# A change to a kernel

A Trainium2 kernel in Tile for eight cores. Each change is traced through the code before it is run; then its result is given, and at the end why.

## The inputs

From the reference program:

~~~python
kernel_name = 'mk_decoder_postln_d1_seqx_r8_197fe4'
~~~

The reference program's inputs, by name, type and shape, before any split over the cores:

~~~text
x: bfloat16 [16, 56, 256]
ctx_1024: bfloat16 [16, 1500, 128]
L0_attn_Wq: bfloat16 [16, 256, 16]
L0_attn_bq: bfloat16 [16, 16]
L0_attn_Wk: bfloat16 [16, 256, 16]
L0_attn_bk: bfloat16 [16, 16]
L0_attn_Wv: bfloat16 [16, 256, 16]
L0_attn_bv: bfloat16 [16, 16]
L0_attn_Wo: bfloat16 [256, 256]
L0_attn_bo: bfloat16 [256]
L0_xattn_Wq: bfloat16 [256, 2048]
L0_xattn_Wk: bfloat16 [128, 2048]
L0_xattn_Wv: bfloat16 [128, 2048]
L0_xattn_Wo: bfloat16 [2048, 256]
L0_xattn_gq: bfloat16 [128]
L0_xattn_gk: bfloat16 [128]
L0_ffn_proj1: bfloat16 [1024, 256]
L0_ffn_proj1_bias: bfloat16 [1024]
L0_ffn_proj2: bfloat16 [256, 1024]
L0_ffn_proj2_bias: bfloat16 [256]
L0_ffn_gate_w: bfloat16 [256, 8]
~~~

## The kernel

This version passes the check below. Lines that stand in the diff are not repeated here, as marked.

~~~python
# ... lines 1 to 3 stand in the diff
from concourse import mybir
F32 = mybir.dt.float32
BF16 = mybir.dt.bfloat16
AF = mybir.ActivationFunctionType
OP = mybir.AluOpType
AX = mybir.AxisListType
H = 16
# ... lines 11 to 16 stand in the diff
    return {
# ... lines 18 to 39 stand in the diff
        wq = wt("wq", [128, 2, H * 128])
        wo = wt("wo", [128, H, 256])
        p1n = wt("p1n", [128, 8, 256])
        p2n = wt("p2n", [128, 2, 1024])
        sq_w = wt("sq_w", [128, H, 2, 16])
        sk_w = wt("sk_w", [128, H, 2, 16])
# ... lines 46 to 146 stand in the diff
                        qk_ps[:, 2 * i + m, :],
# ... lines 148 to 307 stand in the diff
            if k == 1:
                act.copy(dst, c_ps[:, :, 0:125])
            else:
                dve.tensor_copy(dst, c_ps[:, :, 0:125])
# ... lines 312 to 329 stand in the diff
                for t in range(4):
                    pe.matmul(
                        ss_ps[:, blk, t, h : h + 1],
                        lhsT=sqs[h][:, 125 * t : 125 * t + 128],
                        rhs=ones[:, 0:1],
                        start=True,
# ... lines 336 to 342 stand in the diff
                    rhs=ctxT[:, blk, 0:503],
                    start=True,
                    stop=True,
                )
                sq = S.tile([128, 504], BF16, name="sq", tag="sq", bufs=10)
                if h % 5 in (1, 3):
                    kc = S.tile([128, 504], BF16, name="kc", tag="kc", bufs=4)
                    dve.tensor_copy(kc[:, 0:503], k_ps[:, 0:503])
                    pool.tensor_mul(sq[:, 0:503], kc[:, 0:503], kc[:, 0:503])
# ... lines 352 to 362 stand in the diff
                epsk[:],
            )
            yield
        def attend(blk, av):
            b = blk // 3
            def weighted(tt, pr):
                for i in range(7):
                    w_ = pr[0:125, 128 * i : 128 * i + 128]
                    if i < 6:
                        parts = [(av[i // 3], 129 * (i % 3), 0, 129)]
                    else:
                        parts = [(av[0], 387, 0, 125), (av[1], 387, 125, 129)]
                    for a_, at, lo, hi in parts:
                        pe.matmul(
                            a_[:, at : at + hi - lo],
                            lhsT=w_,
                            rhs=ctxn[0:125, b, tt, lo:hi],
                            start=(tt == 0 and i % 3 == 0 and i < 6),
                            stop=(tt == 11),
                            skip_group_check=True,
                        )
            last = None
            for t in range(4):
# ... lines 386 to 392 stand in the diff
                        rhs=qp[:, b, 8 * g : 8 * g + 8, :],
                        start=True,
                        stop=True,
                    )
                    dve.tensor_mul(
                        sc[:, 8 * g : 8 * g + 8],
                        s_ps[:],
                        rk[:, blk, t, 8 * g : 8 * g + 8].unsqueeze(2).to_broadcast([128, 8, Q]),
                    )
                pr = S.tile([128, H * Q], BF16, name="pr", tag="pr", bufs=4)
                act.activation(pr[:], sc[:].rearrange("p a b -> p (a b)"), AF.Exp)
                if last is not None:
                    weighted(*last)
                last = (tt, pr)
                yield
            weighted(*last)
            yield
        def values(b, av):
            p0 = 64 * b
            rows_ = slice(p0, p0 + Q)
            an = S.tile([128, 7, 128], BF16, name="an", tag="an")
            rd = S.tile([128, 7], F32, name="rd", tag="rd", bufs=2)
            v = [a_[:, 0:387].rearrange("p (n c) -> p n c", c=129) for a_ in av]
            for k in range(2):
                dve.reciprocal(rd[:, 3 * k : 3 * k + 3], v[k][:, :, 128])
            dve.reciprocal(rd[:, 6:7], av[1][:, 390:391])
            for k in range(2):
                dve.tensor_mul(
                    an[:, 3 * k : 3 * k + 3, :],
                    v[k][:, :, 0:128],
                    rd[:, 3 * k : 3 * k + 3].unsqueeze(2).to_broadcast([128, 3, 128]),
# ... lines 424 to 439 stand in the diff
                        ot_ps[:, i, :],
                        lhsT=wv[:, 128 * h : 128 * h + 128],
                        rhs=aT[:, Q * h : Q * h + Q],
                        start=True,
                        stop=True,
                    )
                if g == 0:
# ... lines 447 to 473 stand in the diff
                    )
                    for c in range(2):
                        pe.matmul(
                            h_ps[:, i, :],
                            lhsT=p1T[:, c, 128 * j : 128 * j + 128],
                            rhs=x2T[:, c, :],
                            start=False,
# ... lines 481 to 518 stand in the diff
        values(1, av2)
        ffn()
        every = wt("every", [128, 8, 256])
        with tc.collective(replica_groups=GROUP, shared_outs=[every[:]], sems=1) as cc:
            (recv,) = cc.sems
            cc.remote_dma_broadcast_einops(every[:], final[:], remote_sem=recv, repeat="R p f -> S p R f")
            cc.wait_inc(recv, 16, acquire=[every[:]])
        o4 = out.rearrange("(r b) i e -> b i r e", b=NB)
        for b in range(NB):
            nc.sync.dma_start(o4[b], every[64 * b : 64 * b + Q])
~~~

## The check

Each version is built for the chip and then run in the instruction-level simulator with its race detector on. The run must end, and the outputs must be finite and agree with the reference within bounds. A version can fail by a data race, a semaphore race, a deadlock, NaN or inf, wrong values, a read of memory that it has not written, or a refusal by the build. The simulator fills memory that was never written with NaN and refuses most reads of bytes that still belong to an earlier tile. Tile gives a tile its slot at its first write; tiles of one tag take their slots in the order in which the code first writes them, while other ready work may be reordered; a deadlock over slots is found when the kernel is built.

## Change 1, to the kernel above

~~~diff
--- before.py
+++ after.py
@@ -1,3 +1,4 @@
+import ml_dtypes
 import numpy as np
 import concourse.bass as bass
 import concourse.tile as tile
@@ -11,6 +12,7 @@
 Q = 56
 KV = 1500
 NB = 2
+NEG = -3.0e38
 ROWS = ("core_a", "core_b", "hbm")
 GROUP = [list(range(8))]
 def input_shard_spec():
@@ -18,22 +20,37 @@
         "x": (ROWS, None, None),
         "ctx_1024": (ROWS, None, None),
     }
+def tables():
+    p = np.arange(128)
+    ident = np.eye(128)
+    causal = np.where((np.arange(64)[None, :] <= (p % 64)[:, None]) & (np.arange(64)[None, :] < Q), 0.0, NEG)
+    odd = ((p // 16) % 2)[:, None] == np.arange(2)[None, :]
+    half = (p // 64)[:, None] == np.arange(2)[None, :]
+    return np.concatenate([ident, causal, odd, half], axis=1).astype(ml_dtypes.bfloat16)
 def kernel(tc: tile.TileContext, ins: dict, outs: list) -> None:
     nc = tc.nc
     ins = {k: v[tuple(slice(None) for _ in v.shape)] for k, v in ins.items()}
     out = outs[0][:, :, :]
-    pe, act, dve, pool = nc.tensor, nc.scalar, nc.vector, nc.gpsimd
-    ident_d = nc.inline_tensor(np.eye(128, dtype=np.float32))
+    pe, act, dve, pool, sp = nc.tensor, nc.scalar, nc.vector, nc.gpsimd, nc.sync
+    tab_d = nc.inline_tensor(tables())
     with (
-        nc.allow_low_precision(reason="0/1 tables"),
+        nc.allow_low_precision(reason="bf16 operands, fp32 sums"),
         tc.sbuf_pool(name="w", bufs=1) as W,
         tc.sbuf_pool(name="work", bufs=2) as S,
-        tc.psum_pool(name="kp", bufs=5) as KP,
+        tc.psum_pool(name="kp", bufs=3) as KP,
+        tc.psum_pool(name="xp", bufs=2) as XP,
         tc.psum_pool(name="av", bufs=2) as AV,
         tc.psum_pool(name="ss", bufs=1) as SSP,
     ):
         def wt(name, shape, dt=BF16):
             return W.tile(shape, dt, name=name)
+        def kp(name, shape, dt=F32):
+            return KP.tile(shape, dt, name=name, tag="kp")
+        def xp(name, shape, dt=F32):
+            return XP.tile(shape, dt, name=name, tag="xp")
+        def avp(name, shape, dt=F32):
+            return AV.tile(shape, dt, name=name, tag="av")
+        tab = wt("tab", [128, 196])
         ctxn = wt("ctxn", [128, NB, 12, 130])
         wk = wt("wk", [128, H * 128])
         wv = wt("wv", [128, H * 128])
@@ -46,101 +63,88 @@
         sv_w = wt("sv_w", [128, H, 2, 16])
         so_w = wt("so_w", [128, 2, 256])
         x_in = wt("x_in", [128, 256])
-        bqkv = wt("bqkv", [128, 3, 2])
-        gg = wt("gg", [128, 2])
-        rows = wt("rows", [1, 256 + 1024 + 256])
-        act.preload_act_table_set("natural_log_exp_and_others")
+        names = ("L0_attn_bq", "L0_attn_bk", "L0_attn_bv", "L0_attn_bo", "L0_xattn_gq", "L0_xattn_gk",
+                 "L0_ffn_proj1_bias", "L0_ffn_proj2_bias")
+        sizes = (256, 256, 256, 256, 128, 128, 1024, 256)
+        row = {n: wt("r_" + n, [1, s]) for n, s in zip(names, sizes)}
         dve.memset(x_in[:], 0.0)
         cx = [ins["ctx_1024"][b].rearrange("(p t) c -> p t c", t=12) for b in range(NB)]
         def ld_ctx(eng, b, k):
             eng.dma_start(ctxn[0:125, b, 4 * k : 4 * k + 4, 0:128], cx[b][:, 4 * k : 4 * k + 4, :])
-        def ld_row(eng, nm, a, n):
-            eng.dma_start(rows[:, a : a + n], ins[nm].rearrange("(o e) -> o e", o=1))
-        sp = nc.sync
-        ld_ctx(sp, 0, 0)
-        sp.dma_start(wk[:, 0:1024], ins["L0_xattn_Wk"][:, 0:1024])
         for b in range(NB):
-            act.dma_start(x_in[64 * b : 64 * b + Q, :], ins["x"][b])
-        for w_, nm, eng in (
-            (sq_w, "L0_attn_Wq", act),
-            (sk_w, "L0_attn_Wk", pool),
-            (sv_w, "L0_attn_Wv", pool),
-        ):
-            eng.dma_start(w_[:], ins[nm].rearrange("h (p j) d -> p h j d", j=2))
+            sp.dma_start(x_in[64 * b : 64 * b + Q, :], ins["x"][b])
+        act.dma_start(tab[:], tab_d[:, :])
+        for w_, nm in ((sq_w, "L0_attn_Wq"), (sk_w, "L0_attn_Wk")):
+            sp.dma_start(w_[:], ins[nm].rearrange("h (p j) d -> p h j d", j=2))
+        ld_ctx(act, 0, 0)
+        act.dma_start(wk[:, 0:1024], ins["L0_xattn_Wk"][:, 0:1024])
+        act.preload_act_table_set("natural_log_exp_and_others")
+        sp.dma_start(sv_w[:], ins["L0_attn_Wv"].rearrange("h (p j) d -> p h j d", j=2))
+        sp.dma_start(wk[:, 1024:2048], ins["L0_xattn_Wk"][:, 1024:2048])
+        for nm in names:
+            n = ins[nm]
+            pool.dma_start(row[nm][:], (n.rearrange("h d -> (h d)") if len(n.shape) == 2 else n).rearrange("(o e) -> o e", o=1))
         ld_ctx(sp, 0, 1)
-        sp.dma_start(wk[:, 1024:2048], ins["L0_xattn_Wk"][:, 1024:2048])
-        for i, nm in enumerate(("L0_attn_bq", "L0_attn_bk", "L0_attn_bv")):
-            pool.dma_start(
-                bqkv[:, i, :], ins[nm].rearrange("h d -> (h d)").rearrange("(c p) -> p c", p=128)
-            )
+        sp.dma_start(so_w[:], ins["L0_attn_Wo"].rearrange("(c p) e -> p c e", p=128))
         ld_ctx(sp, 0, 2)
-        sp.dma_start(so_w[:], ins["L0_attn_Wo"].rearrange("(c p) e -> p c e", p=128))
-        sp.dma_start(wq[:], ins["L0_xattn_Wq"].rearrange("(c p) n -> p c n", p=128))
-        ld_row(pool, "L0_attn_bo", 0, 256)
-        pool.dma_start(gg[:, 0:1], ins["L0_xattn_gq"].rearrange("(p o) -> p o", o=1))
-        pool.dma_start(gg[:, 1:2], ins["L0_xattn_gk"].rearrange("(p o) -> p o", o=1))
+        wq_d = ins["L0_xattn_Wq"].rearrange("(c p) n -> p c n", p=128)
         for k in range(3):
             ld_ctx(sp, 1, k)
-        ld_row(pool, "L0_ffn_proj1_bias", 256, 1024)
-        ld_row(pool, "L0_ffn_proj2_bias", 1280, 256)
+            if k < 2:
+                sp.dma_start(wq[:, :, 1024 * k : 1024 * k + 1024], wq_d[:, :, 1024 * k : 1024 * k + 1024])
         sp.dma_start(p1n[:], ins["L0_ffn_proj1"].rearrange("(j p) e -> p j e", p=128))
         sp.dma_start(p2n[:], ins["L0_ffn_proj2"].rearrange("(c p) n -> p c n", p=128))
         sp.dma_start(wv[:], ins["L0_xattn_Wv"])
         sp.dma_start(wo[:], ins["L0_xattn_Wo"].rearrange("(h p) e -> p h e", p=128))
-        def band(t, n, width):
-            pool.memset(t, 1.0)
-            for base, cm, st in ((0, 1, -width), (width - 1, -1, width)):
-                pool.affine_select(
-                    out=t, in_=t, pattern=[[st, n]], compare_op=OP.is_ge, fill=0.0, base=base, channel_multiplier=cm
-                )
-        ident = wt("ident", [128, 128])
-        band(ident[:], 128, 1)
+        ident = tab[:, 0:128]
+        causal = tab[:, 128:192]
+        odd = tab[:, 192:194]
+        half = tab[:, 194:196]
         ones = wt("ones", [128, 128])
         dve.memset(ones[:], 1.0)
-        bd8 = wt("bd8", [128, 8])
-        band(bd8[:], 8, 16)
-        bd2 = wt("bd2", [112, 2])
-        band(bd2[:], 2, 56)
-        mask = wt("mask", [128, Q], F32)
-        pool.memset(mask[:], 0.0)
-        for b in range(NB):
-            pool.affine_select(
-                out=mask[64 * b : 64 * b + 64, :],
-                in_=mask[64 * b : 64 * b + 64, :],
-                pattern=[[-1, Q]],
-                compare_op=OP.is_ge,
-                fill=-3.0e38,
-                base=0,
-                channel_multiplier=1,
+        epsk = wt("epsk", [128, 1], F32)
+        dve.memset(epsk[:], 128.0e-5)
+        eps1 = wt("eps1", [128, 1], F32)
+        dve.memset(eps1[:], 1.0e-5)
+        pool.memset(ctxn[:, :, :, 128:130], 1.0)
+        ctxT = wt("ctxT", [128, 6, 504])
+        pool.memset(ctxT[:, :, 500:504], 0.0)
+        x2 = wt("x2", [128, 256])
+        dve.memset(x2[:], 0.0)
+        def rsqrt(dst, src, bias, scale=1.0):
+            tmp = S.tile([128, int(np.prod(dst.shape[1:]))], F32, name="ln_tmp", tag="ln_tmp")
+            act.activation(tmp[:], src, AF.Ln, bias=bias, scale=scale)
+            act.activation(dst, tmp[:], AF.Exp, scale=-0.5)
+        def layernorm(r, dst, p0, n):
+            sl = slice(p0, p0 + n)
+            st = S.tile([128, 6], F32, name="st", tag="st")
+            mv = S.tile([128, 2], F32, name="mv", tag="mv")
+            lt = S.tile([128, 1], F32, name="lt", tag="lt")
+            rstd = S.tile([128, 1], F32, name="rstd", tag="rstd")
+            dve.bn_stats(st[sl], r)
+            dve.bn_aggr(mv[sl], st[sl])
+            act.activation(lt[sl], mv[sl, 1:2], AF.Ln, bias=eps1[sl])
+            act.activation(rstd[sl], lt[sl], AF.Exp, scale=-0.5)
+            dve.tensor_scalar(dst, r, mv[sl, 0:1], rstd[sl], op0=OP.subtract, op1=OP.mult)
+        tp = xp("tp", [128, 2, 128], BF16)
+        for c in range(2):
+            pe.transpose(tp[:, c, :], x_in[:].rearrange("t (p j) -> t j p", j=2)[:, c, :], ident)
+        xT = wt("xT", [128, 2, 128])
+        dve.tensor_copy(xT[:], tp[:])
+        s_ps = [avp(f"s_ps{m}", [128, 8, 64]) for m in range(2)]
+        for m in range(2):
+            pe.matmul(
+                s_ps[m][:],
+                lhsT=ident,
+                rhs=causal.unsqueeze(1).to_broadcast([128, 8, 64]),
+                start=True,
+                stop=False,
+                skip_group_check=True,
             )
-        epsk = wt("epsk", [128, 1], F32)
-        dve.memset(epsk[:], 128.0 * 1e-5)
-        eps1 = wt("eps1", [128, 1], F32)
-        dve.memset(eps1[:], 1e-5)
-        g2 = wt("g2", [128, 1], F32)
-        dve.tensor_mul(g2[:], gg[:, 0:1], gg[:, 1:2])
-        bf = wt("bf", [128, 3, 2], F32)
-        dve.tensor_copy(bf[:], bqkv[:])
-        for b in range(NB):
-            pool.memset(ctxn[0:125, b, :, 128:129], 1.0)
-        x2b = wt("x2b", [128, 256])
-        pool.memset(x2b[:], 0.0)
-        x2 = wt("x2", [128, 256], F32)
-        pool.memset(x2[:], 0.0)
-        def rsqrt(dst, src, bias, scale=1.0, pre=None):
-            tmp = S.tile([dst.shape[0], int(np.prod(dst.shape[1:]))], F32, name="ln_tmp", tag="ln_tmp")
-            t = tmp[:]
-            act.activation(t, src, AF.Ln, bias=bias, scale=scale)
-            act.activation(dst, t, AF.Exp, scale=-0.5)
-        xT = wt("xT", [128, 2, 128])
-        tp = KP.tile([128, 2, 128], BF16, name="tp", tag="kp")
-        for c in range(2):
-            pe.transpose(tp[:, c, :], x_in[:].rearrange("t (p j) -> t j p", j=2)[:, c, :], ident[:])
-        dve.tensor_copy(xT[:], tp[:])
-        qk_ps = KP.tile([128, 4, 128], F32, name="qk_ps", tag="kp")
-        for i, raw in enumerate((sq_w, sk_w)):
+        qk_ps = xp("qk_ps", [128, 4, 128])
+        for i, (raw, nm) in enumerate(((sq_w, "L0_attn_bq"), (sk_w, "L0_attn_bk"))):
             w_ = wt(f"qkw{i}", [128, 2, H, 16])
-            dve.tensor_copy(w_[:], raw[:].rearrange("p h j d -> p j h d"))
+            (dve.tensor_copy if i else act.copy)(w_[:], raw[:].rearrange("p h j d -> p j h d"))
             for m in range(2):
                 for c in range(2):
                     pe.matmul(
@@ -148,160 +152,163 @@
                         lhsT=w_[:, c, 8 * m : 8 * m + 8, :],
                         rhs=xT[:, c, :],
                         start=(c == 0),
-                        stop=(c == 1),
-                    )
-        qT = wt("qT", [128, 2, 128])
-        kT = wt("kT", [128, 2, 128])
-        for m in range(2):
-            dve.tensor_scalar(qT[:, m, :], qk_ps[:, m, :], bf[:, 0, m : m + 1], 0.25, op0=OP.add, op1=OP.mult)
-            dve.tensor_scalar(kT[:, m, :], qk_ps[:, 2 + m, :], bf[:, 1, m : m + 1], None, op0=OP.add)
-        kbd = wt("kbd", [128, 2, NB, 8, Q])
-        for m in range(2):
-            for b in range(NB):
-                pool.tensor_mul(
-                    kbd[:, m, b],
-                    kT[:, m, 64 * b : 64 * b + Q].unsqueeze(1).to_broadcast([128, 8, Q]),
-                    bd8[:].unsqueeze(2).to_broadcast([128, 8, Q]),
-                )
-        vbd = []
-        for b in range(NB):
-            v_ps = KP.tile([112, 256], F32, name="v_ps", tag="kp")
-            for c in range(2):
-                xd = S.tile([128, 2, Q], BF16, name="xd", tag="xd", bufs=4)
-                pool.tensor_copy(
-                    xd[:], xT[:, c, 64 * b : 64 * b + Q].unsqueeze(1).to_broadcast([128, 2, Q])
-                )
-                pe.matmul(v_ps[:], lhsT=xd[:], rhs=sv_w[:, :, c, :], start=(c == 0), stop=(c == 1))
-            vb = wt(f"vbd{b}", [112, 8, 2, 16])
-            dve.tensor_mul(
-                vb[:],
-                v_ps[:].rearrange("p (g r d) -> p g r d", g=8, r=2),
-                bd2[:].unsqueeze(1).unsqueeze(3).to_broadcast([112, 8, 2, 16]),
-            )
-            vbd.append(vb)
-        s_sb = wt("s_sb", [128, H, Q], F32)
-        for m in range(2):
-            s_ps = KP.tile([128, 8, Q], F32, name="s_ps", tag="kp")
-            for b in range(NB):
+                        stop=False,
+                    )
                 pe.matmul(
-                    s_ps[64 * b : 64 * b + 64],
-                    lhsT=qT[:, m, 64 * b : 64 * b + 64],
-                    rhs=kbd[:, m, b],
-                    start=True,
+                    qk_ps[:, 2 * i + m, :],
+                    lhsT=row[nm][:, 128 * m : 128 * m + 128],
+                    rhs=ones[0:1, :],
+                    start=False,
                     stop=True,
                 )
-            dve.tensor_add(
-                s_sb[:, 8 * m : 8 * m + 8, :],
-                s_ps[:],
-                mask[:].unsqueeze(1).to_broadcast([128, 8, Q]),
+        qT = wt("qT", [128, 2, 128])
+        act.activation(qT[:], qk_ps[:, 0:2, :], AF.Copy, scale=0.25)
+        kbd = wt("kbd", [128, 2, NB, 2, 64])
+        for m in range(2):
+            dve.tensor_mul(
+                kbd[:, m],
+                qk_ps[:, 2 + m, :].rearrange("p (b k) -> p b k", b=NB).unsqueeze(2).to_broadcast([128, NB, 2, 64]),
+                odd.unsqueeze(1).unsqueeze(3).to_broadcast([128, NB, 2, 64]),
             )
-        mx = wt("mx", [128, H], F32)
-        dve.tensor_reduce(mx[:], s_sb[:], axis=AX.X, op=OP.max)
-        pool.tensor_sub(s_sb[:], s_sb[:], mx[:].unsqueeze(2).to_broadcast([128, H, Q]))
-        prob = wt("prob", [128, H, Q])
-        act.activation(prob[:], s_sb[:], AF.Exp)
-        sm = wt("sm", [128, H], F32)
-        dve.tensor_reduce(sm[:], prob[:], axis=AX.X, op=OP.add)
-        rs = wt("rs", [128, H], F32)
-        dve.reciprocal(rs[:], sm[:])
-        pt_ps = KP.tile([112, 8, 128], BF16, name="pt_ps", tag="kp")
-        for g in range(8):
-            pe.transpose(pt_ps[:, g, :], prob[:, 2 * g : 2 * g + 2, :], ident[:])
-        pT = wt("pTs", [112, 8, 128])
-        act.copy(pT[:], pt_ps[:])
-        y_ps = KP.tile([128, 256], F32, name="y_ps", tag="kp")
+        v_ps = xp("v_ps", [128, NB, 256])
         for b in range(NB):
-            for g in range(8):
+            for r in range(2):
+                for c in range(2):
+                    pe.matmul(
+                        v_ps[64 * r : 64 * r + 64, b, :],
+                        lhsT=xT[:, c, 64 * b : 64 * b + 64],
+                        rhs=sv_w[:, :, c, :],
+                        start=(c == 0),
+                        stop=False,
+                    )
                 pe.matmul(
-                    y_ps[64 * b : 64 * b + 64, 32 * g : 32 * g + 32],
-                    lhsT=pT[:, g, 64 * b : 64 * b + 64],
-                    rhs=vbd[b][:, g],
-                    start=True,
+                    v_ps[64 * r : 64 * r + 64, b, :],
+                    lhsT=ones[0:1, 0:64],
+                    rhs=row["L0_attn_bv"][:],
+                    start=False,
                     stop=True,
                 )
-        y = wt("y", [128, H, 16])
+        vbd = wt("vbd", [128, NB, 8, 34])
+        pool.tensor_copy(
+            vbd[:, :, :, 32:34].rearrange("p b g r -> p (b g) r"),
+            half.unsqueeze(1).to_broadcast([128, 16, 2]),
+        )
         dve.tensor_mul(
-            y[:], y_ps[:].rearrange("p (h d) -> p h d", h=H), rs[:].unsqueeze(2).to_broadcast([128, H, 16])
+            vbd[:, :, :, 0:32].rearrange("p b g (r d) -> p (b g) r d", r=2),
+            v_ps[:].rearrange("p b (g r d) -> p (b g) r d", g=8, r=2),
+            half.unsqueeze(1).unsqueeze(3).to_broadcast([128, 16, 2, 16]),
         )
-        yt_ps = KP.tile([128, 2, 128], BF16, name="yt_ps", tag="kp")
+        y_ps = xp("y_ps", [128, 8, 34])
+        for m in range(2):
+            for g in range(4):
+                for b in range(NB):
+                    pe.matmul(
+                        s_ps[m][64 * b : 64 * b + 64, 2 * g : 2 * g + 2, :],
+                        lhsT=qT[32 * g : 32 * g + 32, m, 64 * b : 64 * b + 64],
+                        rhs=kbd[32 * g : 32 * g + 32, m, b],
+                        start=False,
+                        stop=True,
+                        skip_group_check=True,
+                    )
+            mx = S.tile([128, 8], F32, name="mx", tag="mx")
+            dve.tensor_reduce(mx[:], s_ps[m][:], axis=AX.X, op=OP.max)
+            s_sb = S.tile([128, 8, 64], F32, name="s_sb", tag="s_sb")
+            dve.tensor_sub(s_sb[:], s_ps[m][:], mx[:].unsqueeze(2).to_broadcast([128, 8, 64]))
+            prob = S.tile([128, 8, 64], BF16, name="prob", tag="prob")
+            act.activation(prob[:], s_sb[:], AF.Exp)
+            pt_ps = avp("pt_ps", [128, 4, 128], BF16)
+            for g in range(4):
+                pe.transpose(pt_ps[:, g, :], prob[:, 2 * g : 2 * g + 2, :], ident)
+            pT = S.tile([128, 4, 128], BF16, name="pT", tag="pT")
+            act.copy(pT[:], pt_ps[:])
+            for g in range(4):
+                for b in range(NB):
+                    pe.matmul(
+                        y_ps[64 * b : 64 * b + 64, 4 * m + g, :],
+                        lhsT=pT[:, g, 64 * b : 64 * b + 64],
+                        rhs=vbd[:, b, 4 * m + g, :],
+                        start=True,
+                        stop=True,
+                    )
+        rs = wt("rs", [128, 8, 2], F32)
+        dve.reciprocal(rs[:], y_ps[:, :, 32:34])
+        y = wt("y", [128, 8, 2, 16])
+        dve.tensor_mul(
+            y[:],
+            y_ps[:, :, 0:32].rearrange("p g (r d) -> p g r d", r=2),
+            rs[:].unsqueeze(3).to_broadcast([128, 8, 2, 16]),
+        )
+        yt_ps = avp("yt_ps", [128, 2, 128], BF16)
+        for m in range(2):
+            pe.transpose(yt_ps[:, m, :], y[:, 4 * m : 4 * m + 4], ident)
         yT = wt("yT", [128, 2, 128])
+        dve.tensor_copy(yT[:], yt_ps[:])
+        o_ps = xp("o_ps", [128, 256])
+        pe.matmul(o_ps[:], lhsT=ident, rhs=x_in[:], start=True, stop=False)
+        pe.matmul(o_ps[:], lhsT=ones[0:1, :], rhs=row["L0_attn_bo"][:], start=False, stop=False)
         for m in range(2):
-            pe.transpose(yt_ps[:, m, :], y[:, 8 * m : 8 * m + 8, :], ident[:])
-        for m in range(2):
-            dve.tensor_scalar(yT[:, m, :], yt_ps[:, m, :], bf[:, 2, m : m + 1], None, op0=OP.add)
-        o_ps = KP.tile([128, 256], F32, name="o_ps", tag="kp")
-        for m in range(2):
-            pe.matmul(o_ps[:], lhsT=yT[:, m, :], rhs=so_w[:, m, :], start=(m == 0), stop=False)
-        pe.matmul(o_ps[:], lhsT=ones[0:1, :], rhs=rows[:, 0:256], start=False, stop=True)
-        def layernorm(r, dst, p0, n):
-            st = S.tile([128, 6], F32, name="st", tag="st")
-            mv = S.tile([128, 2], F32, name="mv", tag="mv")
-            rstd = S.tile([128, 1], F32, name="rstd", tag="rstd")
-            sl = slice(p0, p0 + n)
-            dve.bn_stats(st[sl], r)
-            dve.bn_aggr(mv[sl], st[sl])
-            lt = S.tile([128, 1], F32, name="lt", tag="lt")
-            act.activation(lt[sl], mv[sl, 1:2], AF.Ln, bias=eps1[sl])
-            act.activation(rstd[sl], lt[sl], AF.Exp, scale=-0.5)
-            dve.tensor_scalar(dst, r, mv[sl, 0:1], rstd[sl], op0=OP.subtract, op1=OP.mult)
-        r1 = wt("r1", [128, 256], F32)
-        dve.tensor_add(r1[:], o_ps[:], x_in[:])
-        x1 = wt("x1", [128, 256], F32)
-        layernorm(r1[:], x1[:], 0, 128)
-        x1b = wt("x1b", [128, 256])
-        pool.tensor_copy(x1b[:], x1[:])
-        x1t_ps = KP.tile([128, 2, 128], BF16, name="x1t_ps", tag="kp")
+            pe.matmul(o_ps[:], lhsT=yT[:, m, :], rhs=so_w[:, m, :], start=False, stop=(m == 1))
+        x1 = wt("x1", [128, 256])
+        layernorm(o_ps[:], x1[:], 0, 128)
+        x1t_ps = avp("x1t_ps", [128, 2, 128], BF16)
         for c in range(2):
-            pe.transpose(x1t_ps[:, c, :], x1b[:, 128 * c : 128 * c + 128], ident[:])
-        x1T = wt("x1T", [128, 2, NB, Q])
-        for c in range(2):
-            dve.tensor_copy(
-                x1T[:, c], x1t_ps[:, c, :].rearrange("p (b q) -> p b q", b=NB)[:, :, 0:Q]
-            )
+            pe.transpose(x1t_ps[:, c, :], x1[:, 128 * c : 128 * c + 128], ident)
+        x1T = wt("x1T", [128, 2, 128])
+        dve.tensor_copy(x1T[:], x1t_ps[:])
+        g2r = wt("g2r", [1, 128], F32)
+        g2b = wt("g2b", [1, 128])
+        dve.tensor_mul(g2r[:], row["L0_xattn_gq"][:], row["L0_xattn_gk"][:])
+        g2_ps = kp("g2_ps", [128, 1])
+        one32 = wt("one32", [1, 1], F32)
+        dve.memset(one32[:], 1.0)
+        pe.matmul(g2_ps[:], lhsT=g2r[:], rhs=one32[:], start=True, stop=True)
+        g2 = wt("g2", [128, 1], F32)
+        dve.tensor_copy(g2[:], g2_ps[:])
         wkT = wt("wkT", [128, H, 128])
         for g in range(2):
-            t_ps = KP.tile([128, 8, 128], BF16, name="t_ps", tag="kp")
+            t_ps = kp("t_ps", [128, 8, 128], BF16)
             for i in range(8):
                 h = 8 * g + i
-                pe.transpose(t_ps[:, i, :], wk[:, 128 * h : 128 * h + 128], ident[:])
-            dve.tensor_copy(wkT[:, 8 * g : 8 * g + 8, :], t_ps[:])
+                pe.transpose(t_ps[:, i, :], wk[:, 128 * h : 128 * h + 128], ident)
+            act.activation(
+                wkT[:, 8 * g : 8 * g + 8, :].rearrange("p a b -> p (a b)"),
+                t_ps[:].rearrange("p a b -> p (a b)"),
+                AF.Copy,
+                scale=g2[:],
+            )
         qp = wt("qp", [128, NB, H, Q])
-        for g in range(4):
-            q_ps = KP.tile([128, 4, NB * Q], F32, name="q_ps", tag="kp")
-            for i in range(4):
-                h = 4 * g + i
+        def queries(b, g, ps):
+            q_ps = ps("q_ps", [128, 8, Q])
+            for i in range(8):
+                h = 8 * g + i
                 for c in range(2):
                     pe.matmul(
                         q_ps[:, i, :],
                         lhsT=wq[:, c, 128 * h : 128 * h + 128],
-                        rhs=x1T[:, c],
+                        rhs=x1T[:, c, 64 * b : 64 * b + Q],
                         start=(c == 0),
                         stop=(c == 1),
                     )
-            qs = S.tile([128, 4 * NB * Q], BF16, name="qs", tag="qs")
-            act.activation(qs[:], q_ps[:].rearrange("p a b -> p (a b)"), AF.Square)
-            m_ps = KP.tile([128, 4 * NB * Q], F32, name="m_ps", tag="kp")
+            qs = S.tile([128, 8, Q], BF16, name="qs", tag="qs")
+            act.activation(qs[:], q_ps[:], AF.Square)
+            qr = S.tile([128, 8, Q], BF16, name="qr", tag="qr")
+            dve.tensor_copy(qr[:], q_ps[:])
+            m_ps = ps("m_ps", [128, 8 * Q])
             pe.matmul(m_ps[:], lhsT=ones[:], rhs=qs[:], start=True, stop=True)
-            rq = S.tile([128, 4 * NB * Q], F32, name="rq", tag="rq")
+            rq = S.tile([128, 8 * Q], F32, name="rq", tag="rq")
             rsqrt(rq[:], m_ps[:], eps1[:], scale=1.0 / 128)
-            qh = S.tile([128, 4, NB * Q], BF16, name="qh", tag="qh")
-            dve.scalar_tensor_tensor(
-                qh[:].rearrange("p a b -> p (a b)"),
-                q_ps[:].rearrange("p a b -> p (a b)"),
-                g2[:],
+            qp_ps = ps("qp_ps", [128, 8, Q])
+            for i in range(8):
+                pe.matmul(qp_ps[:, i], lhsT=wkT[:, 8 * g + i, :], rhs=qr[:, i, :], start=True, stop=True)
+            dve.tensor_mul(
+                qp[:, b, 8 * g : 8 * g + 8, :].rearrange("p a b -> p (a b)"),
+                qp_ps[:].rearrange("p a b -> p (a b)"),
                 rq[:],
-                op0=OP.mult,
-                op1=OP.mult,
             )
-            qp_ps = KP.tile([128, 4, NB, Q], F32, name="qp_ps", tag="kp")
-            for i in range(4):
-                pe.matmul(qp_ps[:, i], lhsT=wkT[:, 4 * g + i, :], rhs=qh[:, i, :], start=True, stop=True)
-            for b in range(NB):
-                dve.tensor_copy(qp[:, b, 4 * g : 4 * g + 4, :], qp_ps[:, :, b, :])
-        ctxT = wt("ctxT", [128, 6, 504])
-        pool.memset(ctxT[:, :, 500:504], 0.0)
+        for g in range(2):
+            queries(0, g, xp)
         def ctx_transpose(b, k):
-            c_ps = KP.tile([128, 4, 128], BF16, name="c_ps", tag="kp")
+            c_ps = kp("c_ps", [128, 4, 128], BF16)
             for i in range(4):
                 pe.transpose(c_ps[:, i, 0:125], ctxn[0:125, b, 4 * k + i, 0:128], ident[0:125, 0:125])
             dst = ctxT[:, 3 * b + k, 0:500].rearrange("p (t k) -> p t k", t=4)
@@ -312,18 +319,17 @@
         p1T = wt("p1T", [128, 2, 1024])
         p2T = wt("p2T", [128, 8, 256])
         def ffn_weights(c):
-            t_ps = KP.tile([128, 8, 128], BF16, name="t_ps", tag="kp")
+            t_ps = kp("t_ps", [128, 8, 128], BF16)
             for j in range(8):
-                pe.transpose(t_ps[:, j, :], p1n[:, j, 128 * c : 128 * c + 128], ident[:])
+                pe.transpose(t_ps[:, j, :], p1n[:, j, 128 * c : 128 * c + 128], ident)
             act.copy(p1T[:, c, :], t_ps[:].rearrange("p a b -> p (a b)"))
-            t_ps = KP.tile([128, 8, 128], BF16, name="t_ps", tag="kp")
+            t_ps = kp("t_ps", [128, 8, 128], BF16)
             for j in range(8):
-                pe.transpose(t_ps[:, j, :], p2n[:, c, 128 * j : 128 * j + 128], ident[:])
-            dve.tensor_copy(p2T[:, :, 128 * c : 128 * c + 128], t_ps[:])
+                pe.transpose(t_ps[:, j, :], p2n[:, c, 128 * j : 128 * j + 128], ident)
+            act.copy(p2T[:, :, 128 * c : 128 * c + 128], t_ps[:])
         ss_ps = SSP.tile([128, 6, 4, H], F32, name="ss_ps")
         rk = wt("rk", [128, 6, 4, H], F32)
         final = wt("final", [128, 256])
-        LAG = 6
         def norms(blk):
             sqs = {}
             def reduce(h):
@@ -336,7 +342,7 @@
                         stop=True,
                     )
             for h in range(H):
-                k_ps = KP.tile([128, 512], F32, name="k_ps", tag="kp")
+                k_ps = kp("k_ps", [128, 512])
                 pe.matmul(
                     k_ps[:, 0:503],
                     lhsT=wk[:, 128 * h : 128 * h + 128],
@@ -352,11 +358,8 @@
                 else:
                     act.activation(sq[:, 0:503], k_ps[:, 0:503], AF.Square)
                 sqs[h] = sq
-                if h >= LAG:
-                    reduce(h - LAG)
+                reduce(h)
                 yield
-            for h in range(H - LAG, H):
-                reduce(h)
             rsqrt(
                 rk[:, blk].rearrange("p a b -> p (a b)"),
                 ss_ps[:, blk].rearrange("p a b -> p (a b)"),
@@ -386,7 +389,7 @@
                 tt = 4 * (blk % 3) + t
                 sc = S.tile([128, H, Q], F32, name="sc", tag="sc", bufs=3)
                 for g in range(2):
-                    s_ps = KP.tile([128, 8, Q], F32, name="st_ps", tag="kp")
+                    s_ps = xp("st_ps", [128, 8, Q])
                     pe.matmul(
                         s_ps[:],
                         lhsT=ctxT[:, blk, 125 * t : 125 * t + 128],
@@ -424,16 +427,16 @@
                 )
             act.activation(an[:, 6, 0:125], av[0][:, 387:512], AF.Copy, scale=rd[:, 6:7])
             act.activation(an[:, 6, 125:128], av[1][:, 387:390], AF.Copy, scale=rd[:, 6:7])
-            at_ps = KP.tile([128, 7, 128], BF16, name="at_ps", tag="kp")
+            at_ps = kp("at_ps", [128, 7, 128], BF16)
             for i in range(7):
-                pe.transpose(at_ps[:, i, :], an[:, i, :], ident[:])
+                pe.transpose(at_ps[:, i, :], an[:, i, :], ident)
             aT = S.tile([128, H * Q], BF16, name="aT", tag="aT")
             af = at_ps[:].rearrange("p a b -> p (a b)")
             act.copy(aT[:, 0:448], af[:, 0:448])
             dve.tensor_copy(aT[:, 448:896], af[:, 448:896])
             oT = S.tile([128, H, Q], BF16, name="oT", tag="oT")
             for g in range(2):
-                ot_ps = KP.tile([128, 8, Q], F32, name="ot_ps", tag="kp")
+                ot_ps = kp("ot_ps", [128, 8, Q])
                 for i in range(8):
                     h = 8 * g + i
                     pe.matmul(
@@ -447,27 +450,25 @@
                     dve.tensor_copy(oT[:, 0:8], ot_ps[:])
                 else:
                     act.copy(oT[:, 8:16], ot_ps[:])
-            xo_ps = KP.tile([128, 256], F32, name="xo_ps", tag="kp")
+            xo_ps = kp("xo_ps", [128, 256])
+            pe.matmul(xo_ps[rows_], lhsT=ident[:, p0 : p0 + Q], rhs=x1[:], start=True, stop=False)
             for h in range(H):
-                pe.matmul(xo_ps[rows_], lhsT=oT[:, h, :], rhs=wo[:, h, :], start=(h == 0), stop=(h == 15))
-            r2 = S.tile([128, 256], F32, name="r2", tag="r2")
-            dve.tensor_add(r2[rows_], xo_ps[rows_], x1[rows_])
-            layernorm(r2[rows_], x2[rows_], p0, Q)
-            dve.tensor_copy(x2b[rows_], x2[rows_])
+                pe.matmul(xo_ps[rows_], lhsT=oT[:, h, :], rhs=wo[:, h, :], start=False, stop=(h == 15))
+            layernorm(xo_ps[rows_], x2[rows_], p0, Q)
         def ffn():
-            xt_ps = KP.tile([128, 2, 128], BF16, name="xt_ps", tag="kp")
+            xt_ps = kp("xt_ps", [128, 2, 128], BF16)
             for c in range(2):
-                pe.transpose(xt_ps[:, c, :], x2b[:, 128 * c : 128 * c + 128], ident[:])
+                pe.transpose(xt_ps[:, c, :], x2[:, 128 * c : 128 * c + 128], ident)
             x2T = wt("x2T", [128, 2, 128])
             dve.tensor_copy(x2T[:], xt_ps[:])
             hT = wt("hT", [128, 8, 128])
             for g in range(2):
-                h_ps = KP.tile([128, 4, 128], F32, name="h_ps", tag="kp")
+                h_ps = kp("h_ps", [128, 4, 128])
                 for i in range(4):
                     j = 4 * g + i
                     pe.matmul(
                         h_ps[:, i, :],
-                        lhsT=rows[:, 256 + 128 * j : 256 + 128 * j + 128],
+                        lhsT=row["L0_ffn_proj1_bias"][:, 128 * j : 128 * j + 128],
                         rhs=ones[0:1, :],
                         start=True,
                         stop=False,
@@ -481,38 +482,34 @@
                             stop=(c == 1),
                         )
                 act.activation(hT[:, 4 * g : 4 * g + 4, :], h_ps[:], AF.Gelu)
-            f_ps = KP.tile([128, 256], F32, name="f_ps", tag="kp")
-            pe.matmul(f_ps[:], lhsT=ones[0:1, :], rhs=rows[:, 1280:1536], start=True, stop=False)
+            f_ps = kp("f_ps", [128, 256])
+            pe.matmul(f_ps[:], lhsT=ones[0:1, :], rhs=row["L0_ffn_proj2_bias"][:], start=True, stop=False)
+            pe.matmul(f_ps[:], lhsT=ident, rhs=x2[:], start=False, stop=False)
             for j in range(8):
                 pe.matmul(f_ps[:], lhsT=hT[:, j, :], rhs=p2T[:, j, :], start=False, stop=(j == 7))
-            r3 = S.tile([128, 256], F32, name="r3", tag="r3")
-            dve.tensor_add(r3[:], f_ps[:], x2[:])
-            layernorm(r3[:], final[:], 0, 128)
+            layernorm(f_ps[:], final[:], 0, 128)
         def run(*gens):
             for g in gens:
                 for _ in g:
                     pass
-        def weave(slow, fast):
-            fast = iter(fast)
-            for _ in slow:
-                for _ in range(3):
-                    next(fast, None)
-            for _ in fast:
-                pass
         for k in range(3):
             ctx_transpose(0, k)
             run(norms(k))
         ctx_transpose(1, 0)
+        av = [avp(f"av{k}", [128, 512]) for k in range(2)]
+        run(attend(0, av))
+        for g in range(2):
+            queries(1, g, kp)
         run(norms(3))
+        ctx_transpose(1, 1)
+        run(norms(4))
+        run(attend(1, av))
+        ctx_transpose(1, 2)
+        run(norms(5))
+        run(attend(2, av))
         for c in range(2):
             ffn_weights(c)
-        ctx_transpose(1, 1)
-        ctx_transpose(1, 2)
-        av = [AV.tile([128, 512], F32, name=f"av{k}", tag="av") for k in range(2)]
-        weave(attend(0, av), norms(4))
-        weave(attend(1, av), norms(5))
-        run(attend(2, av))
-        av2 = [AV.tile([128, 512], F32, name=f"av{k}", tag="av") for k in range(2)]
+        av2 = [avp(f"av{k}", [128, 512]) for k in range(2)]
         values(0, av)
         for k in range(3):
             run(attend(3 + k, av2))
~~~

### Trace

1. Inventory by hunk, no judgement.
 - Host tables and pools: a bf16 inline table `tab_d` [128,196]; PSUM pools become kp 3, xp 2, av 2, ss 1.
 - Loads: `ident`, `causal`, `odd` and `half` are slices of `tab`; bias rows become `row[...]` [1,s]; queues are reordered; `x2` becomes bf16.
 - Self-attention: `s_ps` (tag av) is seeded with the mask through PE; biases enter as K=1 matmuls; scores use K=32 slices; `vbd` gains two sum columns; `y_ps` becomes [128,8,34].
 - `x1` becomes bf16, and residuals go through `ident` matmuls.
 - `g2` is folded into `wkT`; `queries(b, g, ps)` runs per batch.
 - `norms` loses LAG; `attend` scores move to tag xp; the weave is replaced by sequential runs.
 - `values` and `ffn`: residuals through PE, layernorm reads PSUM.

2. PSUM space. 3+2+2+1 = 8 tiles. Among the largest are [128,512] F32, `v_ps` [128,2,256] F32 and `t_ps` [128,8,128] bf16, each 2048 bytes, so one bank each. `ss_ps` is 6·4·16·4 = 1536 bytes. Eight banks are used and eight exist. Closed.

3. Table contents. 128+64+2+2 = 196 columns, matching `wt("tab", [128, 196])`. `tab` is loaded by `act.dma_start(tab[:], tab_d[:, :])` before its first reader in code. `NEG = -3.0e38` fits bf16. The seed matmul gives 1·NEG plus products 0·NEG = -0, hence finite. Rows with p%64 of 56 to 63 still allow columns 0..55, so every row has an unmasked maximum, and `tensor_sub` stays finite. No NaN source is here.

4. Could tag av deadlock? First writes run `s_ps0`, `s_ps1`, `pt_ps` (m=0), `pt_ps` (m=1), `yt_ps`, `x1t_ps`, `av0`, `av1`. The first `pt_ps` needs `s_ps0` released. Its last accessor is `dve.tensor_sub(s_sb[:], s_ps[m][:], ...)`, which precedes the transposes. The second `pt_ps` can take the other slot after `s_ps1`'s subtraction, or the first after `act.copy(pT[:], pt_ps[:])`. `av2` waits for `values(0, av)`, written earlier in the code. No cycle.

5. Tag xp runs `tp`, `qk_ps`, `v_ps`, `y_ps`, `o_ps`, then `q_ps`, `m_ps`, `qp_ps`, and later `st_ps`. `v_ps` takes `tp`'s slot after the copy to `xT`; `y_ps` takes `qk_ps`'s after the `kbd` products. `qp_ps` needs `q_ps` free: its readers are the Square and the copy to `qr`, both earlier and independent of `qp_ps`. The same sequence with kp has three slots. Closed.

6. Projection groups. For `qk_ps` each (i,m) runs c=0 start, c=1, then bias with stop. A later start clears bits of the whole bank, but every earlier group is already complete, so its data stays. For `v_ps`, r=0 uses partitions 0..63 and r=1 uses 64..127; b=1 starts only after both b=0 groups complete. Bias operands are [1,128] with [1,128], and [1,64] with [1,256]. Sums are right.

7. Score arithmetic. Rows 32g..32g+31 of `qT[:, m]` hold heads 8m+2g and 8m+2g+1; `odd` zeroes the other head in `kbd`. For m=0, g=0 the output is columns `[0:2, :]`; for m=1, g=3 it is heads 14 and 15. `rhs` is [32,2,64], N = 128, and the output slice is [64,2,64]. The seed set the bits across the bank, so start=False adds to the mask. Values are as intended if the writes are ordered.

8. Are those score writes ordered? The lines are
`s_ps[m][64 * b : 64 * b + 64, 2 * g : 2 * g + 2, :]`,
`lhsT=qT[32 * g : 32 * g + 32, m, 64 * b : 64 * b + 64]`,
`rhs=kbd[32 * g : 32 * g + 32, m, b]`.
Operands with K=32 starting at partitions 0, 32, 64 and 96 land in four different row groups. With m=0: (g=0,b=0) is row tile 0 into partitions 0..63 of the `s_ps0` bank; (g=0,b=1) is row tile 0 into 64..127; (g=1,b=0) is row tile 32 into partitions 0..63 of the same bank; (g=3,b=1) is row tile 96 into 64..127, again that bank. Four row tiles thus write each quadrant of one bank, at disjoint columns.

9. Do disjoint columns or program order protect them? The Trainium skill's page "TensorE: Matmul & The Clock Gate" says that matmuls in distinct row groups run concurrently, about 4 ns apart; issue and completion order are kept, but the spans overlap. Its page "PSUM — Partial Sum Buffer" says different row tiles may not access one bank at the same time, that software must synchronize them, and that two such writes into one bank × quadrant raise the collision error at four or more fp32 columns. Here each write has 128 columns.

10. Does anything synchronize them? Between (g=0,b=0) and (g=1,b=0) stands only (g=0,b=1), on the same engine. The next reader, `dve.tensor_reduce(mx[:], s_ps[m][:], ...)`, comes after all eight writes. Tile gives two TensorE instructions queue order only, which suffices except across row tiles. `skip_group_check=True` concerns accumulation groups and adds no wait. The question stays open into a finding: a PSUM bank conflict among TensorE writes, for both m=0 and m=1.

11. Do the K=1 bias matmuls raise the same thing? They start at partition 0, and their neighbours with K=128 also occupy row group 0. No second disjoint row tile is involved. This one closes.

12. `y_ps`: `pT` supplies all 128 rows, so only column tiles differ. `vbd` columns 32:34 are `half`, giving both head sums; `dve.reciprocal(rs[:], y_ps[:, :, 32:34])` reads [128,8,2]. The masked rows 56..63 of each key half have probability 0. `bv` added before the weighted mean equals `bv` added after it. Good.

13. Operand legality. Each new DVE product has at most one PSUM tensor (`qk_ps`, `v_ps`, `y_ps`, `qp_ps`). `pool` touches only SBUF. `bn_stats` reads `o_ps`, `xo_ps` or `f_ps` alone. The `g2_ps` matmul has two F32 operands, [1,128] and [1,1]. DMAs touch no PSUM.

14. Cross-attention scale. `wkT[d,h,:]` is scaled per partition d by `g2[d]`, and `rq` is constant over partitions because of the `ones` matmul, so applying it after `qp_ps` is equivalent. `queries(1, g, kp)` runs before `attend(3, av2)`. `ctx_transpose(1, k)` precedes each `norms(3 + k)`.

15. Never-written reads. `ctxn[:, :, :, 128:130]` is fully set; `x2` is zeroed, so rows 56..63 and 120..127 are defined for the transposes; `x_in` likewise. `xo_ps[rows_]` is read only where written. Nothing found.

16. Ranking. Slots, shapes, sums and initialisation hold. The one fault is step 8: four row tiles write one bank × quadrant with no wait between them, first met at m=0, g=1. The uncertainty is whether the check watches conflicts inside one engine. The forecast is a PSUM bank conflict, reported as a race.

Verdict before the run: it fails with a data race (chance of passing: 30 in 100).

### Result

The version failed with a data race.

~~~text
concourse.bass_interp.WorkerRaceCondition: Worker process crashed during simulation: 1 (exit code 1), 2 (exit code 1), 3 (exit code 1), 4 (exit code 1), 5 (exit code 1), 6 (exit code 1), 7 (exit code 1), 8 (exit code 1)
Worker 1 raised bass_rust.PsumBankConflict: PSUM bank conflict (core 0): PE WRITE(s_ps0_181) and the earlier PE WRITE(s_ps0_181) both use PSUM bank 5, partitions 0-31, and nothing orders them: the earlier instruction is PE instruction #61 and engine PE is only synchronized with PE instructions through #32. PSUM collision: two Tensor Engine matmuls from different row tiles (stationary operands at SBUF partitions 0 and 32, tiling mode 32x64) write the same PSUM bank quadrant (partitions 0-63 and 0-63) without ordering. The PE array runs different row tiles of one tiling mode concurrently; on trn [cut]
Prior Instruction I-224 :  PE Matmult wait:S[DVE_88]>=10 out=[dt.float32@s_ps0_181_set:[[512, 64], [1, 128]]] in=[dt.bfloat16@kbd_204_set:[[512, 32], [1, 128]], dt.bfloat16@qT_202_set:[[256, 32], [1, 64]]] start_tensor_calc=False stop_tensor_calc=True tile_size=(32, 64) tile_position=(0, 0) ldweights=False  layer=timed_kernel
Current Instruction I-226 :  PE Matmult out=[dt.float32@s_ps0_181_set+128:[[512, 64], [1, 128]]] in=[dt.bfloat16@kbd_204_set+16384:[[512, 32], [1, 128]], dt.bfloat16@qT_202_set+8192:[[256, 32], [1, 64]]] start_tensor_calc=False stop_tensor_calc=True tile_size=(32, 64) tile_position=(32, 0) ldweights=False  layer=timed_kernel
Prior Instruction Traceback:
File "kernel.py", line 205, in kernel
pe.matmul(
Current Instruction Traceback:
File "kernel.py", line 205, in kernel
~~~

## Trying a fix

Step 8 found it: #61 (I-224, position (0, 0)) and I-226 (position (32, 0)) write `s_ps0_181`, bank 5, unordered. A repair must leave one row tile per bank. Full-height scores do so without more banks; `kbd` then needs all eight heads separated. `s_ps1` needs the same.

~~~diff
--- before.py
+++ after.py
@@ -25,7 +25,7 @@
     ident = np.eye(128)
     causal = np.where((np.arange(64)[None, :] <= (p % 64)[:, None]) & (np.arange(64)[None, :] < Q), 0.0, NEG)
-    odd = ((p // 16) % 2)[:, None] == np.arange(2)[None, :]
+    own = (p // 16)[:, None] == np.arange(8)[None, :]
     half = (p // 64)[:, None] == np.arange(2)[None, :]
-    return np.concatenate([ident, causal, odd, half], axis=1).astype(ml_dtypes.bfloat16)
+    return np.concatenate([ident, causal, own, half], axis=1).astype(ml_dtypes.bfloat16)
 def kernel(tc: tile.TileContext, ins: dict, outs: list) -> None:
     nc = tc.nc
@@ -51,5 +51,5 @@
         def avp(name, shape, dt=F32):
             return AV.tile(shape, dt, name=name, tag="av")
-        tab = wt("tab", [128, 196])
+        tab = wt("tab", [128, 202])
         ctxn = wt("ctxn", [128, NB, 12, 130])
         wk = wt("wk", [128, H * 128])
@@ -99,6 +99,6 @@
         ident = tab[:, 0:128]
         causal = tab[:, 128:192]
-        odd = tab[:, 192:194]
-        half = tab[:, 194:196]
+        own = tab[:, 192:200]
+        half = tab[:, 200:202]
         ones = wt("ones", [128, 128])
         dve.memset(ones[:], 1.0)
@@ -164,10 +164,10 @@
         qT = wt("qT", [128, 2, 128])
         act.activation(qT[:], qk_ps[:, 0:2, :], AF.Copy, scale=0.25)
-        kbd = wt("kbd", [128, 2, NB, 2, 64])
+        kbd = wt("kbd", [128, 2, NB, 8, 64])
         for m in range(2):
             dve.tensor_mul(
                 kbd[:, m],
-                qk_ps[:, 2 + m, :].rearrange("p (b k) -> p b k", b=NB).unsqueeze(2).to_broadcast([128, NB, 2, 64]),
-                odd.unsqueeze(1).unsqueeze(3).to_broadcast([128, NB, 2, 64]),
+                qk_ps[:, 2 + m, :].rearrange("p (b k) -> p b k", b=NB).unsqueeze(2).to_broadcast([128, NB, 8, 64]),
+                own.unsqueeze(1).unsqueeze(3).to_broadcast([128, NB, 8, 64]),
             )
         v_ps = xp("v_ps", [128, NB, 256])
@@ -201,14 +201,13 @@
         y_ps = xp("y_ps", [128, 8, 34])
         for m in range(2):
-            for g in range(4):
-                for b in range(NB):
-                    pe.matmul(
-                        s_ps[m][64 * b : 64 * b + 64, 2 * g : 2 * g + 2, :],
-                        lhsT=qT[32 * g : 32 * g + 32, m, 64 * b : 64 * b + 64],
-                        rhs=kbd[32 * g : 32 * g + 32, m, b],
-                        start=False,
-                        stop=True,
-                        skip_group_check=True,
-                    )
+            for b in range(NB):
+                pe.matmul(
+                    s_ps[m][64 * b : 64 * b + 64],
+                    lhsT=qT[:, m, 64 * b : 64 * b + 64],
+                    rhs=kbd[:, m, b],
+                    start=False,
+                    stop=True,
+                    skip_group_check=True,
+                )
             mx = S.tile([128, 8], F32, name="mx", tag="mx")
             dve.tensor_reduce(mx[:], s_ps[m][:], axis=AX.X, op=OP.max)
~~~

Each score matmul now spans all 128 rows and writes 8·64 = 512 fp32 columns, exactly one bank; only the column tile differs between batches. Row p belongs to head p // 16 of its half, so `own` keeps the right products. The table grows to 202 columns and `kbd` to 4096 bytes per partition. What remains is a fault hidden later, such as wrong values from the bf16 residuals; that seems the lesser risk. Chance of passing: 86 in 100.

The patched version passed the check.

The run confirms that the unordered pair is gone for `s_ps0` and `s_ps1` and that the eight-head `kbd` gives right values; the patched version was not run on a chip. The patch cures the fault and gives up the K=32 score slices. "A repair must leave one row tile per bank" is too strict: a wait between row tiles would also do. A PSUM tile for each row tile would do as well.

## Why change 1 failed

The deciding rule is in the message and on the Trainium skill's page "PSUM — Partial Sum Buffer": different row tiles may not write one bank quadrant at once, and software must order them. Before the change `lhsT=qT[:, m, 64 * b : 64 * b + 64]` spanned all 128 rows, so no second row tile existed.

The fault is real on a chip too: that page measured error 1004 at four or more fp32 columns per matmul.

The trace in hindsight. The forecast was right. Steps 8 to 10 decided it, and they hold: they name the row tiles, the shared bank and the missing wait.

The doubt in step 16, "whether the check watches conflicts inside one engine", is settled: it does. The m=1 conflict of step 10 was never reached in the failing run, since the check stopped at m=0; the patched version removes both, and its pass shows no second fault behind them.

To carry over. When a change slices the contraction of matmuls to fewer partitions, list the start partition of each stationary operand beside the PSUM bank and quadrant of its output. Two different row tiles of one tiling mode on one bank quadrant need an order, or a bank each.
